# A change to a kernel

A Trainium2 kernel in Tile for eight cores. Each change is traced through the code before it is run; then its result is given, and at the end why.

## The inputs

From the reference program:

~~~python
kernel_name = 'mk_decoder_postln_d1_seqx_r4_370b8a'
~~~

The reference program's inputs, by name, type and shape, before any split over the cores:

~~~text
x: bfloat16 [2, 512, 1024]
ctx_4096: bfloat16 [2, 1024, 1024]
L0_attn_w_q: bfloat16 [1024, 4096]
L0_attn_w_k: bfloat16 [1024, 1024]
L0_attn_w_v: bfloat16 [1024, 1024]
L0_attn_w_o: bfloat16 [4096, 1024]
L0_attn_w_lq: bfloat16 [1024, 256]
L0_attn_w_lk: bfloat16 [256, 4096]
L0_attn_w_lv: bfloat16 [1024, 4096]
L0_attn_w_lo: bfloat16 [4096, 1024]
L0_xattn_x1_scale: bfloat16 [1]
L0_xattn_x1_zp: bfloat16 [1]
L0_xattn_x2_scale: bfloat16 [1]
L0_xattn_x2_zp: bfloat16 [1]
L0_ffn_weight: bfloat16 [1024, 1024]
~~~

## The kernel

This version passes the check below.

~~~python
import numpy as np
import ml_dtypes
import concourse.bass as bass
import concourse.tile as tile
from concourse import mybir
BF = mybir.dt.bfloat16
F32 = mybir.dt.float32
ALU = mybir.AluOpType
ACTF = mybir.ActivationFunctionType
AX = mybir.AxisListType
MAGIC = 12582912.0
GROUPS = [list(range(8))]
ALL = ("core_a", "core_b", "hbm")
def input_shard_spec():
    return {
        "ctx_4096": ("core_a", None, None),
        "L0_attn_w_q": (None, ALL),
        "L0_attn_w_k": (None, ALL),
        "L0_attn_w_v": (None, ALL),
        "L0_attn_w_o": (ALL, None),
        "L0_attn_w_lk": (None, ALL),
        "L0_attn_w_lv": (None, ALL),
        "L0_attn_w_lo": (ALL, None),
    }
def _constants():
    bf = ml_dtypes.bfloat16
    ident = np.eye(128, dtype=np.float32)
    i = np.arange(128)
    mask = np.where(i[None, :] > i[:, None], -1e30, 0.0).astype(np.float32)
    sel = np.zeros((128, 8, 128), np.float32)
    for r in range(8):
        for p in range(16):
            for tu in range(8):
                sel[r * 16 + p, tu, tu * 16 + p] = 1.0
    perm = ident[(i + 64) % 128]
    inv = 1.0 / 10000.0 ** (np.arange(0, 128, 2, dtype=np.float32) / 128.0)
    fr = np.outer(np.arange(512, dtype=np.float32), inv)
    emb = np.concatenate([fr, fr], -1).T
    cos = np.cos(emb)
    sin = np.sin(emb)
    sin[:64] *= -1.0
    sc = 1.0 / np.sqrt(128.0)
    rope = np.stack([cos * sc, sin * sc, cos, sin], 1)
    cst = np.concatenate(
        [ident, mask, perm, sel.reshape(128, 1024), rope.reshape(128, 2048)], 1
    )
    return cst.astype(np.float32).astype(bf)
def kernel(tc: tile.TileContext, ins: dict, outs: list) -> None:
    nc = tc.nc
    out = outs[0]
    x = ins["x"]
    cst_d = nc.inline_tensor(_constants(), name="cst")
    pid = nc.gpsimd.partition_id()
    import contextlib
    with contextlib.ExitStack() as st:
        cp = st.enter_context(tc.tile_pool(name="const", bufs=1))
        wk = st.enter_context(tc.tile_pool(name="work", bufs=2))
        ps = st.enter_context(tc.tile_pool(name="psum", bufs=2, space=bass.MemoryType.PSUM))
        def one(shape, name, dt=BF, tag=None):
            return cp.tile(shape, dt, name=name, tag=tag or name, bufs=1)
        cst = one([128, 384], "cst_sb")
        ident = cst[:, 0:128]
        mask = cst[:, 128:256]
        perm = cst[:, 256:384]
        nc.sync.dma_start(out=cst[:], in_=cst_d[:, 0:384])
        xs = [[one([128, 1024], f"x{b}_{i}") for i in range(4)] for b in range(2)]
        for i in range(4):
            eng = nc.sync if i % 2 else nc.scalar
            eng.dma_start(out=xs[0][i][:], in_=x[0, i * 128 : (i + 1) * 128, :])
        wkk = one([128, 8, 128], "wkk")
        nc.scalar.dma_start(out=wkk[:], in_=ins["L0_attn_w_k"].rearrange("(k p) n -> p k n", p=128))
        xown = one([128, 1024], "xown")
        xv = x.rearrange("b (tu c p) d -> b c tu p d", c=4, p=16)
        nc.gpsimd.dma_start(
            out=xown[:],
            in_=xv[bass.ds(pid // 4, 1), bass.ds(pid % 4, 1), :, :, :].rearrange("b c tu p d -> (b c tu) p d"),
        )
        scl_b = one([128, 4], "sclb")
        for i, n in enumerate(["L0_xattn_x1_scale", "L0_xattn_x1_zp", "L0_xattn_x2_scale", "L0_xattn_x2_zp"]):
            nc.gpsimd.dma_start(out=scl_b[:, i : i + 1], in_=ins[n][:].partition_broadcast(128))
        wq = one([128, 8, 512], "wq")
        wqr = ins["L0_attn_w_q"].rearrange("(k p) n -> p k n", p=128)
        nc.sync.dma_start(out=wq[:, :, 0:256], in_=wqr[:, :, 0:256])
        nc.scalar.dma_start(out=wq[:, :, 256:512], in_=wqr[:, :, 256:512])
        rope = one([128, 4, 512], "rope")
        nc.sync.dma_start(out=rope[:], in_=cst_d[:, 1408:3456].rearrange("p (a n) -> p a n", a=4))
        wlq = one([128, 8, 256], "wlq")
        nc.sync.dma_start(out=wlq[:], in_=ins["L0_attn_w_lq"].rearrange("(k p) n -> p k n", p=128))
        wv = one([128, 8, 128], "wv")
        nc.sync.dma_start(out=wv[:], in_=ins["L0_attn_w_v"].rearrange("(k p) n -> p k n", p=128))
        wlv = one([128, 8, 512], "wlv")
        nc.sync.dma_start(out=wlv[:], in_=ins["L0_attn_w_lv"].rearrange("(k p) n -> p k n", p=128))
        wlk = one([128, 2, 512], "wlk")
        nc.sync.dma_start(out=wlk[:], in_=ins["L0_attn_w_lk"].rearrange("(k p) n -> p k n", p=128))
        for i in range(4):
            nc.sync.dma_start(out=xs[1][i][:], in_=x[1, i * 128 : (i + 1) * 128, :])
        wo = one([128, 8, 1024], "wo")
        for i, n in enumerate(["L0_attn_w_o", "L0_attn_w_lo"]):
            wr = ins[n].rearrange("(k p) n -> p k n", p=128)
            for j in range(2):
                nc.sync.dma_start(out=wo[:, 4 * i + 2 * j : 4 * i + 2 * j + 2, :], in_=wr[:, 2 * j : 2 * j + 2, :])
        sel = one([128, 8, 128], "sel")
        nc.sync.dma_start(out=sel[:], in_=cst_d[:, 384:1408].rearrange("p (a m) -> p a m", a=8))
        lqmine = one([128, 2, 128], "lqmine")
        lqall = one([128, 8, 256], "lqall")
        xT = [one([128, 8, 512], f"xT{b}") for b in range(2)]
        qT = [one([128, 4, 512], f"qT{b}") for b in range(2)]
        kT = [one([128, 512], f"kT{b}") for b in range(2)]
        lkT = [one([128, 4, 512], f"lkT{b}") for b in range(2)]
        vv = [one([128, 4, 128], f"v{b}") for b in range(2)]
        lvv = [one([128, 4, 512], f"lv{b}") for b in range(2)]
        aT = [one([128, 8, 2, 2, 64], f"aT{t}") for t in range(4)]
        recv = [one([128, 2, 1024], f"rc{t}") for t in range(4)]
        coll_scope = contextlib.ExitStack()
        coll = coll_scope.enter_context(
            tc.collective(
                replica_groups=GROUPS,
                shared_outs=[lqall[:]] + [r[:] for r in recv],
                sems=5,
            )
        )
        sems = coll.sems
        def transpose_into(dst, src):
            pt = ps.tile([128, 8, 128], BF, name="xp", tag="pp")
            for k in range(8):
                nc.tensor.transpose(pt[:, k, :], src[:, k * 128 : (k + 1) * 128], ident)
            nc.vector.tensor_copy(out=dst, in_=pt[:])
        def mm_acc(o, pairs):
            n = len(pairs)
            for i, (l, r) in enumerate(pairs):
                nc.tensor.matmul(o, lhsT=l, rhs=r, start=i == 0, stop=i == n - 1)
        def own_lq():
            xoT = one([128, 8, 128], "xoT")
            transpose_into(xoT[:], xown)
            for m in range(2):
                pp = ps.tile([128, 512], F32, name="pp", tag="pp")
                mm_acc(pp[:, 0:128], [(wlq[:, k, m * 128 : (m + 1) * 128], xoT[:, k, :]) for k in range(8)])
                nc.vector.tensor_copy(out=lqmine[:, m, :], in_=pp[:, 0:128])
            inc = coll.remote_dma_broadcast_einops(
                lqall[:], lqmine[:].rearrange("p m n -> p (m n)"), remote_sem=sems[0], repeat="R p f -> S p R f"
            )
            coll.wait_inc(sems[0], inc, acquire=[lqall[:]])
        def rope_out(dst, pp, scaled, b):
            raw = wk.tile([128, 512], BF, name="raw", tag="raw", bufs=4)
            t1 = wk.tile([128, 512], BF, name="t1", tag="t1", bufs=3)
            t2 = wk.tile([128, 512], BF, name="t2", tag="t2", bufs=3)
            nc.scalar.copy(out=raw[:], in_=pp)
            if b == 0:
                sw = ps.tile([128, 512], F32, name="swp", tag="pv", bufs=1)
                nc.tensor.matmul(sw[:], lhsT=perm, rhs=raw[:], start=True, stop=True)
            else:
                sw = wk.tile([128, 512], BF, name="sw", tag="sw", bufs=3)
                nc.sync.dma_start(out=sw[0:64, :], in_=raw[64:128, :])
                nc.sync.dma_start(out=sw[64:128, :], in_=raw[0:64, :])
            c = 0 if scaled else 2
            (nc.vector if b == 0 else nc.gpsimd).tensor_mul(out=t1[:], in0=raw[:], in1=rope[:, c, :])
            nc.vector.tensor_mul(out=t2[:], in0=sw[:], in1=rope[:, c + 1, :])
            nc.vector.tensor_add(out=dst, in0=t1[:], in1=t2[:])
        def transpose_x(b):
            for i in range(4):
                transpose_into(xT[b][:, :, i * 128 : (i + 1) * 128], xs[b][i])
        def proj_k(b):
            pp = ps.tile([128, 512], F32, name="pp", tag="pp")
            mm_acc(pp[:], [(wkk[:, k, :], xT[b][:, k, :]) for k in range(8)])
            rope_out(kT[b][:], pp[:], False, b)
        def proj_q(b, h):
            pp = ps.tile([128, 512], F32, name="pp", tag="pp")
            mm_acc(pp[:], [(wq[:, k, h * 128 : (h + 1) * 128], xT[b][:, k, :]) for k in range(8)])
            rope_out(qT[b][:, h, :], pp[:], True, b)
        def proj_v(b):
            pv = ps.tile([128, 4, 128], F32, name="pp", tag="pp")
            for i in range(4):
                mm_acc(pv[:, i, :], [(xT[b][:, k, i * 128 : (i + 1) * 128], wv[:, k, :]) for k in range(8)])
            nc.scalar.copy(out=vv[b][:], in_=pv[:])
        def proj_lv(b, i):
            pp = ps.tile([128, 512], F32, name="pp", tag="pp")
            mm_acc(pp[:], [(xT[b][:, k, i * 128 : (i + 1) * 128], wlv[:, k, :]) for k in range(8)])
            nc.scalar.copy(out=lvv[b][:, i, :], in_=pp[:])
        def latent_k(b):
            lqv = lqall[:, 4 * b : 4 * b + 4, :].rearrange("p c (m tu q) -> p m tu c q", m=2, tu=8)
            for h in range(4):
                pp = ps.tile([128, 512], F32, name="pp", tag="pp")
                mm_acc(pp[:], [(wlk[:, m, h * 128 : (h + 1) * 128], lqv[:, m]) for m in range(2)])
                rope_out(lkT[b][:, h, :], pp[:], False, b)
        def attention(b, t):
            n = (t + 1) * 128
            for hp in range(2):
                pv = ps.tile([128, 2, 2, 128], F32, name="pv", tag="pv", bufs=1)
                for hh in range(2):
                    h = hp * 2 + hh
                    s = ps.tile([128, 2, 512], F32, name="s", tag="s", bufs=2)
                    qt = qT[b][:, h, t * 128 : (t + 1) * 128]
                    for y in range(2):
                        kk = kT[b][:, 0:n] if y == 0 else lkT[b][:, h, 0:n]
                        nc.tensor.matmul(s[:, y, 0:n], lhsT=qt, rhs=kk, start=True, stop=False)
                        nc.tensor.matmul(s[:, y, t * 128 : n], lhsT=ident, rhs=mask, start=False, stop=True)
                    nm = wk.tile([128, 2], F32, name="nm", tag="nm", bufs=4)
                    nc.vector.tensor_reduce(out=nm[:], in_=s[:, :, 0:n], axis=AX.X, op=ALU.max, negate=True)
                    p = wk.tile([128, 2, 512], BF, name="p", tag="p", bufs=3)
                    sm = wk.tile([128, 2], F32, name="sm", tag="sm", bufs=4)
                    rs = wk.tile([128, 2], F32, name="rs", tag="rs", bufs=4)
                    for y in range(2):
                        nc.scalar.activation(
                            out=p[:, y, 0:n], in_=s[:, y, 0:n], func=ACTF.Exp,
                            bias=nm[:, y : y + 1], scale=1.0, accum_out=sm[:, y : y + 1],
                        )
                    nc.vector.reciprocal(out=rs[:], in_=sm[:])
                    for y in range(2):
                        nc.vector.tensor_scalar(
                            out=p[:, y, 0:n], in0=p[:, y, 0:n], scalar1=rs[:, y : y + 1], scalar2=None, op0=ALU.mult
                        )
                    pt = ps.tile([128, 2, 512], BF, name="tp", tag="pt", bufs=1)
                    for y in range(2):
                        for j in range(t + 1):
                            nc.tensor.transpose(
                                pt[:, y, j * 128 : (j + 1) * 128], p[:, y, j * 128 : (j + 1) * 128], ident
                            )
                    pts = wk.tile([128, 2, 512], BF, name="pts", tag="pts", bufs=3)
                    nc.vector.tensor_copy(out=pts[:, :, 0:n], in_=pt[:, :, 0:n])
                    for y in range(2):
                        mm_acc(
                            pv[:, y, hh, :],
                            [
                                (
                                    vv[b][:, j, :] if y == 0 else lvv[b][:, j, h * 128 : (h + 1) * 128],
                                    pts[:, y, j * 128 : (j + 1) * 128],
                                )
                                for j in range(t + 1)
                            ],
                        )
                for y in range(2):
                    nc.scalar.copy(
                        out=aT[t][:, 4 * y + 2 * hp : 4 * y + 2 * hp + 2, :, b, :],
                        in_=pv[:, y].rearrange("p h (u q) -> p h u q", u=2),
                    )
        def oproj(t):
            os_ = wk.tile([128, 2, 1024], BF, name="os", tag="os", bufs=2)
            for u in range(2):
                for nh in range(2):
                    pp = ps.tile([128, 512], F32, name="pp", tag="pp")
                    mm_acc(
                        pp[:],
                        [
                            (aT[t][:, k, u].rearrange("p b q -> p (b q)"), wo[:, k, nh * 512 : (nh + 1) * 512])
                            for k in range(8)
                        ],
                    )
                    nc.scalar.copy(out=os_[:, u, nh * 512 : (nh + 1) * 512], in_=pp[:])
            inc = coll.remote_dma_broadcast_einops(
                recv[t][:], os_[:], remote_sem=sems[1 + t], rearrange="R (S p) u n -> S (R p) u n"
            )
            coll.wait_inc(sems[1 + t], inc, acquire=[recv[t][:]])
        transpose_x(0)
        proj_k(0)
        for h in range(4):
            proj_q(0, h)
        own_lq()
        proj_v(0)
        for i in range(4):
            proj_lv(0, i)
        latent_k(0)
        transpose_x(1)
        attention(0, 0)
        proj_k(1)
        proj_q(1, 0)
        proj_q(1, 1)
        attention(0, 1)
        proj_q(1, 2)
        proj_q(1, 3)
        latent_k(1)
        attention(0, 2)
        proj_v(1)
        proj_lv(1, 0)
        proj_lv(1, 1)
        attention(0, 3)
        proj_lv(1, 2)
        proj_lv(1, 3)
        attention(1, 3)
        oproj(3)
        ctx = [one([128, 4, 1024], "ctx0", tag="xT1"), one([128, 4, 1024], "ctx1", tag="wq")]
        cr = ins["ctx_4096"][0].rearrange("(k p) n -> p k n", p=128)
        for k in range(8):
            nc.gpsimd.dma_start(out=ctx[k // 4][:, k % 4, :], in_=cr[:, k, :])
        wfh = [one([128, 4, 1024], "wf0", tag="xT0"), one([128, 4, 1024], "wf1", tag="wlv")]
        wfr = ins["L0_ffn_weight"].rearrange("(k p) n -> p k n", p=128)
        for k in range(8):
            nc.gpsimd.dma_start(out=wfh[k // 4][:, k % 4, :], in_=wfr[:, k, :])
        scl = one([128, 4], "scl", F32, tag="lqmine")
        nc.vector.tensor_copy(out=scl[:], in_=scl_b[:])
        rcs = one([128, 2], "rcs", F32)
        nc.vector.reciprocal(out=rcs[:, 0:1], in_=scl[:, 0:1])
        nc.vector.reciprocal(out=rcs[:, 1:2], in_=scl[:, 2:3])
        s12 = one([128, 1], "s12", F32)
        nc.vector.scalar_tensor_tensor(
            out=s12[:], in0=scl[:, 0:1], scalar=-1.0, in1=scl[:, 2:3], op0=ALU.mult, op1=ALU.mult
        )
        c255 = one([128, 1], "c255", F32)
        nc.gpsimd.memset(c255[:], 255.0)
        def quant_ctx(k):
            ck = ctx[k // 4][:, k % 4, :]
            a = wk.tile([128, 1024], F32, name="qa", tag="qa", bufs=2)
            nc.scalar.activation(out=a[:], in_=ck, func=ACTF.Relu, scale=rcs[:, 1:2], bias=scl[:, 3:4])
            nc.scalar.activation(out=a[:], in_=a[:], func=ACTF.Relu, scale=-1.0, bias=c255[:])
            nc.gpsimd.tensor_scalar(
                out=a[:], in0=a[:], scalar1=1.0, scalar2=MAGIC + 1.0, op0=ALU.mult, op1=ALU.add
            )
            nc.gpsimd.tensor_scalar(
                out=a[:], in0=a[:], scalar1=1.0, scalar2=-(MAGIC + 256.0), op0=ALU.mult, op1=ALU.add
            )
            nc.gpsimd.tensor_scalar(
                out=ck, in0=a[:], scalar1=1.0, scalar2=scl[:, 3:4], op0=ALU.mult, op1=ALU.add
            )
        q2 = ctx
        for k in range(4):
            quant_ctx(k)
        attention(1, 2)
        oproj(2)
        wm8 = one([128, 8], "wm8", F32)
        for k in range(8):
            nc.vector.tensor_reduce(
                out=wm8[:, k : k + 1], in_=wfh[k // 4][:, k % 4, :], axis=AX.X, op=ALU.max, apply_absolute_value=True
            )
        wm = one([128, 1], "wm", F32)
        nc.vector.tensor_reduce(out=wm[:], in_=wm8[:], axis=AX.X, op=ALU.max)
        identf = one([128, 128], "identf", F32)
        nc.gpsimd.tensor_copy(out=identf[:], in_=ident)
        onesr = one([1, 128], "onesr", F32)
        nc.gpsimd.memset(onesr[:], 1.0)
        pw = ps.tile([128, 512], F32, name="pp", tag="pp")
        nc.tensor.transpose(pw[0:1, 0:128], wm[:], identf[:])
        wm1 = one([1, 1], "wm1", F32)
        nc.vector.tensor_reduce(out=wm1[:], in_=pw[0:1, 0:128], axis=AX.X, op=ALU.max)
        pw2 = ps.tile([128, 512], F32, name="pp", tag="pp")
        nc.tensor.matmul(pw2[:, 0:1], lhsT=onesr[:], rhs=wm1[:], start=True, stop=True)
        ws = one([128, 2], "ws", F32)
        nc.vector.tensor_scalar(out=ws[:, 1:2], in0=pw2[:, 0:1], scalar1=1e-12, scalar2=1.0 / 448.0, op0=ALU.max, op1=ALU.mult)
        nc.vector.reciprocal(out=ws[:, 0:1], in_=ws[:, 1:2])
        attention(1, 1)
        oproj(1)
        for k in range(4, 8):
            quant_ctx(k)
        for w in wfh:
            nc.vector.tensor_scalar(
                out=w[:], in0=w[:], scalar1=ws[:, 0:1], scalar2=448.0, op0=ALU.mult, op1=ALU.min
            )
            nc.vector.tensor_scalar(out=w[:], in0=w[:], scalar1=-448.0, scalar2=None, op0=ALU.max)
        attention(1, 0)
        oproj(0)
        eps = one([128, 1], "eps", F32)
        nc.gpsimd.memset(eps[:], 1e-5)
        def ln_stats(src):
            stt = wk.tile([128, 2, 6], F32, name="bns", tag="bns", bufs=2)
            for j in range(2):
                nc.vector.bn_stats(out=stt[:, j, :], in_=src[:, j, :])
            mv = wk.tile([128, 2], F32, name="mv", tag="mv", bufs=2)
            nc.vector.bn_aggr(out=mv[:], in_=stt[:])
            r = wk.tile([128, 2], F32, name="rstd", tag="rstd", bufs=2)
            nc.scalar.activation(out=r[:, 0:1], in_=mv[:, 1:2], func=ACTF.Sqrt, bias=eps[:], scale=1.0)
            nc.vector.reciprocal(out=r[:, 0:1], in_=r[:, 0:1])
            nc.vector.scalar_tensor_tensor(
                out=r[:, 1:2], in0=mv[:, 0:1], scalar=-1.0, in1=r[:, 0:1], op0=ALU.mult, op1=ALU.mult
            )
            return r
        y = ps.tile([128, 2, 512], F32, name="s", tag="s", bufs=2)
        for j in range(2):
            pairs = [(ident, xown[:, j * 512 : (j + 1) * 512])]
            for t in range(3, -1, -1):
                for u in range(2):
                    pairs.append((sel[:, 2 * t + u, :], recv[t][:, u, j * 512 : (j + 1) * 512]))
            mm_acc(y[:, j, :], pairs)
        r1 = ln_stats(y)
        x1 = one([128, 2, 512], "x1f", F32, tag="qT0")
        rq = one([128, 2], "rq", F32)
        nc.vector.tensor_mul(out=rq[:], in0=r1[:], in1=rcs[:, 0:1].to_broadcast([128, 2]))
        nc.vector.tensor_add(out=rq[:, 1:2], in0=rq[:, 1:2], in1=scl[:, 1:2])
        q1 = one([128, 2, 512], "q1", tag="wkk")
        qf = one([128, 2, 512], "qf", F32, tag="qT1")
        for j in range(2):
            nc.scalar.activation(out=qf[:, j, :], in_=y[:, j, :], func=ACTF.Identity, scale=rq[:, 0:1], bias=rq[:, 1:2])
            nc.vector.tensor_scalar(out=qf[:, j, :], in0=qf[:, j, :], scalar1=0.0, scalar2=MAGIC, op0=ALU.max, op1=ALU.add)
            nc.vector.tensor_scalar(
                out=q1[:, j, :], in0=qf[:, j, :], scalar1=MAGIC + 255.0, scalar2=MAGIC, op0=ALU.min, op1=ALU.subtract
            )
        for j in range(2):
            nc.scalar.activation(out=x1[:, j, :], in_=y[:, j, :], func=ACTF.Identity, scale=r1[:, 0:1], bias=r1[:, 1:2])
        q1T = one([128, 8, 128], "q1T", tag="wv")
        pt = ps.tile([128, 8, 128], BF, name="tp", tag="pt", bufs=1)
        for k in range(8):
            nc.tensor.transpose(pt[:, k, :], q1[:].rearrange("p a n -> p (a n)")[:, k * 128 : (k + 1) * 128], ident)
        nc.vector.tensor_scalar(out=q1T[:], in0=pt[:], scalar1=scl[:, 1:2], scalar2=None, op0=ALU.subtract)
        y2p = ps.tile([128, 2, 512], F32, name="s", tag="s", bufs=2)
        y2 = one([128, 2, 512], "y2", F32, tag="lkT0")
        for j in range(2):
            mm_acc(y2p[:, j, :], [(q1T[:, k, :], q2[k // 4][:, k % 4, j * 512 : (j + 1) * 512]) for k in range(8)])
            nc.vector.scalar_tensor_tensor(
                out=y2[:, j, :], in0=y2p[:, j, :], scalar=s12[:, 0:1], in1=x1[:, j, :], op0=ALU.mult, op1=ALU.add
            )
        r2 = ln_stats(y2)
        x2 = one([128, 2, 512], "x2", F32, tag="lkT1")
        nc.scalar.activation(out=x2[:], in_=y2[:], func=ACTF.Identity, scale=r2[:, 0:1], bias=r2[:, 1:2])
        xm = one([128, 4], "xm", F32)
        nc.vector.tensor_reduce(out=xm[:, 0:1], in_=x2[:], axis=AX.XY, op=ALU.max, apply_absolute_value=True)
        nc.vector.tensor_scalar(out=xm[:, 1:2], in0=xm[:, 0:1], scalar1=1e-12, scalar2=1.0 / 448.0, op0=ALU.max, op1=ALU.mult)
        nc.vector.reciprocal(out=xm[:, 2:3], in_=xm[:, 1:2])
        nc.vector.tensor_mul(out=xm[:, 3:4], in0=xm[:, 1:2], in1=ws[:, 1:2])
        xq = one([128, 2, 512], "xq", tag="wlk")
        nc.vector.tensor_scalar(out=xq[:], in0=x2[:], scalar1=xm[:, 2:3], scalar2=448.0, op0=ALU.mult, op1=ALU.min)
        xqT = one([128, 8, 128], "xqT", tag="xoT")
        pt = ps.tile([128, 8, 128], BF, name="tp", tag="pt", bufs=1)
        for k in range(8):
            nc.tensor.transpose(pt[:, k, :], xq[:].rearrange("p a n -> p (a n)")[:, k * 128 : (k + 1) * 128], ident)
        nc.vector.tensor_scalar(out=xqT[:], in0=pt[:], scalar1=-448.0, scalar2=None, op0=ALU.max)
        y3p = ps.tile([128, 2, 512], F32, name="s", tag="s", bufs=2)
        y3 = one([128, 2, 512], "y3", F32, tag="lv0")
        for j in range(2):
            mm_acc(y3p[:, j, :], [(xqT[:, k, :], wfh[k // 4][:, k % 4, j * 512 : (j + 1) * 512]) for k in range(8)])
            nc.vector.scalar_tensor_tensor(
                out=y3[:, j, :], in0=y3p[:, j, :], scalar=xm[:, 3:4], in1=x2[:, j, :], op0=ALU.mult, op1=ALU.add
            )
        r3 = ln_stats(y3)
        fin = one([128, 1024], "fin", tag="wkk")
        nc.scalar.activation(
            out=fin[:], in_=y3[:].rearrange("p a n -> p (a n)"), func=ACTF.Identity, scale=r3[:, 0:1], bias=r3[:, 1:2]
        )
        coll_scope.close()
        gath = one([128, 8, 1024], "gath", tag="wo")
        with tc.collective(replica_groups=GROUPS, shared_outs=[gath[:]], sems=1) as c2:
            inc = c2.remote_dma_broadcast_einops(gath[:], fin[:], remote_sem=c2.sems[0], repeat="R p n -> S p R n")
            c2.wait_inc(c2.sems[0], inc, acquire=[gath[:]])
        ov = out.rearrange("b (tu c p) d -> tu b p c d", c=4, p=16)
        for tu in range(8):
            for b in range(2):
                eng = nc.sync if b == 0 else nc.scalar
                eng.dma_start(out=ov[tu, b], in_=gath[tu * 16 : tu * 16 + 16, 4 * b : 4 * b + 4, :])
~~~

## The check

Each version is built for the chip and then run in the instruction-level simulator with its race detector on. The run must end, and the outputs must be finite and agree with the reference within bounds. A version can fail by a data race, a semaphore race, a deadlock, NaN or inf, wrong values, a read of memory that it has not written, or a refusal by the build. The simulator fills memory that was never written with NaN and refuses most reads of bytes that still belong to an earlier tile. Tile gives a tile its slot at its first write; tiles of one tag take their slots in the order in which the code first writes them, while other ready work may be reordered; a deadlock over slots is found when the kernel is built.

## Change 1, to the kernel above

~~~diff
--- before.py
+++ after.py
@@ -3,6 +3,7 @@
 import concourse.bass as bass
 import concourse.tile as tile
 from concourse import mybir
+from concourse.libnrt import PhysicalAddress, get_dma_mask_from_physical, logical_to_physical_core_id
 BF = mybir.dt.bfloat16
 F32 = mybir.dt.float32
 ALU = mybir.AluOpType
@@ -110,13 +111,13 @@
         vv = [one([128, 4, 128], f"v{b}") for b in range(2)]
         lvv = [one([128, 4, 512], f"lv{b}") for b in range(2)]
         aT = [one([128, 8, 2, 2, 64], f"aT{t}") for t in range(4)]
-        recv = [one([128, 2, 1024], f"rc{t}") for t in range(4)]
+        recv = [[one([128, 1024], f"rc{t}_{u}") for u in range(2)] for t in range(4)]
         coll_scope = contextlib.ExitStack()
         coll = coll_scope.enter_context(
             tc.collective(
                 replica_groups=GROUPS,
-                shared_outs=[lqall[:]] + [r[:] for r in recv],
-                sems=5,
+                shared_outs=[lqall[:]] + [r[:] for rt in recv for r in rt],
+                sems=9,
             )
         )
         sems = coll.sems
@@ -234,8 +235,8 @@
                         in_=pv[:, y].rearrange("p h (u q) -> p h u q", u=2),
                     )
         def oproj(t):
-            os_ = wk.tile([128, 2, 1024], BF, name="os", tag="os", bufs=2)
             for u in range(2):
+                os_ = wk.tile([128, 1024], BF, name="os", tag="os", bufs=3)
                 for nh in range(2):
                     pp = ps.tile([128, 512], F32, name="pp", tag="pp")
                     mm_acc(
@@ -245,11 +246,17 @@
                             for k in range(8)
                         ],
                     )
-                    nc.scalar.copy(out=os_[:, u, nh * 512 : (nh + 1) * 512], in_=pp[:])
-            inc = coll.remote_dma_broadcast_einops(
-                recv[t][:], os_[:], remote_sem=sems[1 + t], rearrange="R (S p) u n -> S (R p) u n"
-            )
-            coll.wait_inc(sems[1 + t], inc, acquire=[recv[t][:]])
+                    dst = os_[:, nh * 512 : (nh + 1) * 512]
+                    if t == 0 and nh == 1:
+                        nc.vector.tensor_copy(out=dst, in_=pp[:])
+                    else:
+                        nc.scalar.copy(out=dst, in_=pp[:])
+                sem = sems[1 + 2 * t + u]
+                inc = coll.remote_dma_broadcast_einops(
+                    recv[t][u][:], os_[:], remote_sem=sem, rearrange="R (S p) n -> S (R p) n"
+                )
+                coll.wait_inc(sem, inc, acquire=[recv[t][u][:]])
+            return os_
         transpose_x(0)
         proj_k(0)
         for h in range(4):
@@ -345,88 +352,146 @@
             )
             nc.vector.tensor_scalar(out=w[:], in0=w[:], scalar1=-448.0, scalar2=None, op0=ALU.max)
         attention(1, 0)
-        oproj(0)
+        yy = [ps.tile([128, 2, 512], F32, name="s", tag="s", bufs=2) for j in range(2)]
+        y = [t_[:, 0, :] for t_ in yy]
+        for j in range(2):
+            c = slice(j * 512, (j + 1) * 512)
+            nc.tensor.matmul(y[j], lhsT=ident, rhs=xown[:, c], start=True, stop=False)
+            for t in range(3, 0, -1):
+                for u in range(2):
+                    nc.tensor.matmul(y[j], lhsT=sel[:, 2 * t + u, :], rhs=recv[t][u][:, c], start=False, stop=False)
+        os_last = oproj(0)
         eps = one([128, 1], "eps", F32)
         nc.gpsimd.memset(eps[:], 1e-5)
-        def ln_stats(src):
-            stt = wk.tile([128, 2, 6], F32, name="bns", tag="bns", bufs=2)
-            for j in range(2):
-                nc.vector.bn_stats(out=stt[:, j, :], in_=src[:, j, :])
+        def keep_warm(n, lhsT, rhs):
+            scr = ps.tile([128, 512], F32, name="scr", tag="pp")
+            for i in range(n):
+                nc.tensor.matmul(scr[:], lhsT=lhsT, rhs=rhs, start=True, stop=True)
+        def ln_stats(src, stt):
             mv = wk.tile([128, 2], F32, name="mv", tag="mv", bufs=2)
             nc.vector.bn_aggr(out=mv[:], in_=stt[:])
             r = wk.tile([128, 2], F32, name="rstd", tag="rstd", bufs=2)
             nc.scalar.activation(out=r[:, 0:1], in_=mv[:, 1:2], func=ACTF.Sqrt, bias=eps[:], scale=1.0)
             nc.vector.reciprocal(out=r[:, 0:1], in_=r[:, 0:1])
+            return mv, r
+        def neg_mean_r(mv, r):
             nc.vector.scalar_tensor_tensor(
                 out=r[:, 1:2], in0=mv[:, 0:1], scalar=-1.0, in1=r[:, 0:1], op0=ALU.mult, op1=ALU.mult
             )
-            return r
-        y = ps.tile([128, 2, 512], F32, name="s", tag="s", bufs=2)
-        for j in range(2):
-            pairs = [(ident, xown[:, j * 512 : (j + 1) * 512])]
-            for t in range(3, -1, -1):
-                for u in range(2):
-                    pairs.append((sel[:, 2 * t + u, :], recv[t][:, u, j * 512 : (j + 1) * 512]))
-            mm_acc(y[:, j, :], pairs)
-        r1 = ln_stats(y)
-        x1 = one([128, 2, 512], "x1f", F32, tag="qT0")
-        rq = one([128, 2], "rq", F32)
-        nc.vector.tensor_mul(out=rq[:], in0=r1[:], in1=rcs[:, 0:1].to_broadcast([128, 2]))
-        nc.vector.tensor_add(out=rq[:, 1:2], in0=rq[:, 1:2], in1=scl[:, 1:2])
-        q1 = one([128, 2, 512], "q1", tag="wkk")
-        qf = one([128, 2, 512], "qf", F32, tag="qT1")
-        for j in range(2):
-            nc.scalar.activation(out=qf[:, j, :], in_=y[:, j, :], func=ACTF.Identity, scale=rq[:, 0:1], bias=rq[:, 1:2])
-            nc.vector.tensor_scalar(out=qf[:, j, :], in0=qf[:, j, :], scalar1=0.0, scalar2=MAGIC, op0=ALU.max, op1=ALU.add)
-            nc.vector.tensor_scalar(
-                out=q1[:, j, :], in0=qf[:, j, :], scalar1=MAGIC + 255.0, scalar2=MAGIC, op0=ALU.min, op1=ALU.subtract
-            )
-        for j in range(2):
-            nc.scalar.activation(out=x1[:, j, :], in_=y[:, j, :], func=ACTF.Identity, scale=r1[:, 0:1], bias=r1[:, 1:2])
-        q1T = one([128, 8, 128], "q1T", tag="wv")
-        pt = ps.tile([128, 8, 128], BF, name="tp", tag="pt", bufs=1)
-        for k in range(8):
-            nc.tensor.transpose(pt[:, k, :], q1[:].rearrange("p a n -> p (a n)")[:, k * 128 : (k + 1) * 128], ident)
-        nc.vector.tensor_scalar(out=q1T[:], in0=pt[:], scalar1=scl[:, 1:2], scalar2=None, op0=ALU.subtract)
-        y2p = ps.tile([128, 2, 512], F32, name="s", tag="s", bufs=2)
-        y2 = one([128, 2, 512], "y2", F32, tag="lkT0")
-        for j in range(2):
-            mm_acc(y2p[:, j, :], [(q1T[:, k, :], q2[k // 4][:, k % 4, j * 512 : (j + 1) * 512]) for k in range(8)])
+        def bns():
+            return wk.tile([128, 2, 6], F32, name="bns", tag="bns", bufs=2)
+        half = [slice(0, 512), slice(512, 1024)]
+        keep_warm(8, ident, os_last[:, 512:1024])
+        for u in range(2):
+            for j in range(2):
+                nc.tensor.matmul(y[j], lhsT=sel[:, u, :], rhs=recv[0][u][:, half[j]], start=False, stop=u == 1)
+        keep_warm(10, ident, recv[0][1][:, 0:512])
+        st1 = bns()
+        for j in range(2):
+            nc.vector.bn_stats(out=st1[:, j, :], in_=y[j])
+        mv1, r1 = ln_stats(y, st1)
+        rq = one([128, 3], "rq", F32)
+        nc.vector.tensor_mul(out=rq[:, 0:1], in0=r1[:, 0:1], in1=rcs[:, 0:1])
+        nc.vector.scalar_tensor_tensor(
+            out=rq[:, 1:2], in0=r1[:, 0:1], scalar=-1.0, in1=rcs[:, 0:1], op0=ALU.mult, op1=ALU.mult
+        )
+        nc.vector.scalar_tensor_tensor(
+            out=rq[:, 2:3], in0=mv1[:, 0:1], scalar=rq[:, 1:2], in1=scl[:, 1:2], op0=ALU.mult, op1=ALU.add
+        )
+        neg_mean_r(mv1, r1)
+        q1 = [one([128, 512], f"q1{j}", tag=f"rc3_{j}") for j in range(2)]
+        qf = [one([128, 512], f"qf{j}", F32, tag=f"rc2_{j}") for j in range(2)]
+        q1T = [one([128, 4, 128], f"q1T{j}", tag=f"rc1_{j}") for j in range(2)]
+        x1 = [one([128, 512], f"x1f{j}", F32, tag=f"x1_{j}") for j in range(2)]
+        for j in range(2):
+            nc.scalar.activation(out=qf[j][:], in_=y[j], func=ACTF.Relu, scale=rq[:, 0:1], bias=rq[:, 2:3])
+        for j in range(2):
+            nc.vector.tensor_scalar(out=qf[j][:], in0=qf[j][:], scalar1=255.0, scalar2=MAGIC, op0=ALU.min, op1=ALU.add)
+            nc.vector.tensor_scalar(out=q1[j][:], in0=qf[j][:], scalar1=MAGIC, scalar2=None, op0=ALU.subtract)
+        for j in range(2):
+            nc.scalar.activation(out=x1[j][:], in_=y[j], func=ACTF.Identity, scale=r1[:, 0:1], bias=r1[:, 1:2])
+        def transposed(dst, src, j, op, scalar):
+            pt = ps.tile([128, 4, 128], BF, name="tp", tag="pt" if j == 0 else "pv", bufs=1)
+            for k in range(4):
+                nc.tensor.transpose(pt[:, k, :], src[:, k * 128 : (k + 1) * 128], ident)
+            nc.vector.tensor_scalar(out=dst[:], in0=pt[:], scalar1=scalar, scalar2=None, op0=op)
+        def matmul_1024(lhs, rhs):
+            o = [ps.tile([128, 2, 512], F32, name="s", tag="s", bufs=2) for n in range(2)]
+            o = [t_[:, 0, :] for t_ in o]
+            order = [(0, 0), (1, 0), (0, 1), (1, 1)]
+            for n, jh in order:
+                for k in range(4):
+                    nc.tensor.matmul(
+                        o[n], lhsT=lhs[jh][:, k, :], rhs=rhs[jh][:, k, half[n]],
+                        start=jh == 0 and k == 0, stop=jh == 1 and k == 3,
+                    )
+            return o
+        for j in range(2):
+            transposed(q1T[j], q1[j], j, ALU.subtract, scl[:, 1:2])
+        y2p = matmul_1024(q1T, q2)
+        keep_warm(16, q1T[1][:, 3, :], q2[1][:, 3, 0:512])
+        y2 = [one([128, 512], f"y2{j}", F32, tag=f"x1_{2 + j}") for j in range(2)]
+        st2 = bns()
+        for j in range(2):
             nc.vector.scalar_tensor_tensor(
-                out=y2[:, j, :], in0=y2p[:, j, :], scalar=s12[:, 0:1], in1=x1[:, j, :], op0=ALU.mult, op1=ALU.add
-            )
-        r2 = ln_stats(y2)
-        x2 = one([128, 2, 512], "x2", F32, tag="lkT1")
-        nc.scalar.activation(out=x2[:], in_=y2[:], func=ACTF.Identity, scale=r2[:, 0:1], bias=r2[:, 1:2])
-        xm = one([128, 4], "xm", F32)
-        nc.vector.tensor_reduce(out=xm[:, 0:1], in_=x2[:], axis=AX.XY, op=ALU.max, apply_absolute_value=True)
+                out=y2[j][:], in0=y2p[j], scalar=s12[:, 0:1], in1=x1[j][:], op0=ALU.mult, op1=ALU.add
+            )
+            nc.vector.bn_stats(out=st2[:, j, :], in_=y2[j][:])
+        mv2, r2 = ln_stats(y2, st2)
+        neg_mean_r(mv2, r2)
+        x2 = [one([128, 512], f"x2{j}", F32, tag=f"rc2_{j}") for j in range(2)]
+        nc.scalar.activation(out=x2[0][:], in_=y2[0][:], func=ACTF.Identity, scale=r2[:, 0:1], bias=r2[:, 1:2])
+        nc.vector.tensor_scalar(
+            out=x2[1][:], in0=y2[1][:], scalar1=r2[:, 0:1], scalar2=r2[:, 1:2], op0=ALU.mult, op1=ALU.add
+        )
+        xm = one([128, 8], "xm", F32)
+        for j in (1, 0):
+            nc.vector.tensor_reduce(
+                out=xm[:, 4 + j : 5 + j], in_=x2[j][:], axis=AX.X, op=ALU.max, apply_absolute_value=True
+            )
+        nc.vector.tensor_tensor(out=xm[:, 0:1], in0=xm[:, 4:5], in1=xm[:, 5:6], op=ALU.max)
         nc.vector.tensor_scalar(out=xm[:, 1:2], in0=xm[:, 0:1], scalar1=1e-12, scalar2=1.0 / 448.0, op0=ALU.max, op1=ALU.mult)
         nc.vector.reciprocal(out=xm[:, 2:3], in_=xm[:, 1:2])
         nc.vector.tensor_mul(out=xm[:, 3:4], in0=xm[:, 1:2], in1=ws[:, 1:2])
-        xq = one([128, 2, 512], "xq", tag="wlk")
-        nc.vector.tensor_scalar(out=xq[:], in0=x2[:], scalar1=xm[:, 2:3], scalar2=448.0, op0=ALU.mult, op1=ALU.min)
-        xqT = one([128, 8, 128], "xqT", tag="xoT")
-        pt = ps.tile([128, 8, 128], BF, name="tp", tag="pt", bufs=1)
-        for k in range(8):
-            nc.tensor.transpose(pt[:, k, :], xq[:].rearrange("p a n -> p (a n)")[:, k * 128 : (k + 1) * 128], ident)
-        nc.vector.tensor_scalar(out=xqT[:], in0=pt[:], scalar1=-448.0, scalar2=None, op0=ALU.max)
-        y3p = ps.tile([128, 2, 512], F32, name="s", tag="s", bufs=2)
-        y3 = one([128, 2, 512], "y3", F32, tag="lv0")
-        for j in range(2):
-            mm_acc(y3p[:, j, :], [(xqT[:, k, :], wfh[k // 4][:, k % 4, j * 512 : (j + 1) * 512]) for k in range(8)])
+        xq = [one([128, 512], f"xq{j}", tag=f"rc3_{j}") for j in range(2)]
+        xqT = [one([128, 4, 128], f"xqT{j}", tag=f"rc1_{j}") for j in range(2)]
+        for j in range(2):
+            nc.vector.tensor_scalar(
+                out=xq[j][:], in0=x2[j][:], scalar1=xm[:, 2:3], scalar2=448.0, op0=ALU.mult, op1=ALU.min
+            )
+        for j in range(2):
+            transposed(xqT[j], xq[j], j, ALU.max, -448.0)
+        y3p = matmul_1024(xqT, wfh)
+        y3 = [one([128, 512], f"y3{j}", F32, tag=f"x1_{j}") for j in range(2)]
+        st3 = bns()
+        for j in range(2):
             nc.vector.scalar_tensor_tensor(
-                out=y3[:, j, :], in0=y3p[:, j, :], scalar=xm[:, 3:4], in1=x2[:, j, :], op0=ALU.mult, op1=ALU.add
-            )
-        r3 = ln_stats(y3)
-        fin = one([128, 1024], "fin", tag="wkk")
+                out=y3[j][:], in0=y3p[j], scalar=xm[:, 3:4], in1=x2[j][:], op0=ALU.mult, op1=ALU.add
+            )
+            nc.vector.bn_stats(out=st3[:, j, :], in_=y3[j][:])
+        mv3, r3 = ln_stats(y3, st3)
+        neg_mean_r(mv3, r3)
+        fin = one([128, 1024], "fin", tag="x0_0")
         nc.scalar.activation(
-            out=fin[:], in_=y3[:].rearrange("p a n -> p (a n)"), func=ACTF.Identity, scale=r3[:, 0:1], bias=r3[:, 1:2]
+            out=fin[:, half[0]], in_=y3[0][:], func=ACTF.Identity, scale=r3[:, 0:1], bias=r3[:, 1:2]
+        )
+        nc.vector.tensor_scalar(
+            out=fin[:, half[1]], in0=y3[1][:], scalar1=r3[:, 0:1], scalar2=r3[:, 1:2], op0=ALU.mult, op1=ALU.add
         )
         coll_scope.close()
         gath = one([128, 8, 1024], "gath", tag="wo")
         with tc.collective(replica_groups=GROUPS, shared_outs=[gath[:]], sems=1) as c2:
-            inc = c2.remote_dma_broadcast_einops(gath[:], fin[:], remote_sem=c2.sems[0], repeat="R p n -> S p R n")
-            c2.wait_inc(c2.sems[0], inc, acquire=[gath[:]])
+            for arm in tc.SwitchCoreId([mybir.EngineType.Pool]):
+                rank = arm.logical % 8
+                dst = logical_to_physical_core_id(arm.logical - rank, arm.node_id_4, trn_type="TRN2")
+                pa = PhysicalAddress.from_phys(dst, node_id=arm.node_id_4)
+                mask = get_dma_mask_from_physical(int(arm) % 128, dst)
+                c2.remote_dma(
+                    gath[:, rank, :], fin[:], remote_sem=c2.sems[0],
+                    pid=pa.pnc, routing_id=pa.rid, dma_engine_mask=mask,
+                )
+                if rank == 0:
+                    c2.wait_inc(c2.sems[0], 8 * bin(mask).count("1"), acquire=[gath[:]])
         ov = out.rearrange("b (tu c p) d -> tu b p c d", c=4, p=16)
         for tu in range(8):
             for b in range(2):
~~~

### Trace

1. Hunks in order.
 - Import of `PhysicalAddress`, `get_dma_mask_from_physical` and `logical_to_physical_core_id`.
 - `recv` becomes eight `[128, 1024]` tiles, tags `rc{t}_{u}`; `sems` goes from 5 to 9.
 - `oproj`: `os_` is allocated per u, bufs=3; one send and one `wait_inc` per (t, u) on `sems[1 + 2 * t + u]`; two copies move to VectorE.
 - Tail: `y` becomes two tiles of tag `s`, opened before `oproj(0)`; `keep_warm` writes tag `pp`; the LN, quant and matmul stages are split in halves on tags `rc1_*`, `rc2_*`, `rc3_*`, `x1_*`, `x0_0`, and on PSUM tags `pt` and `pv`.
 - Final gather: the broadcast becomes a `remote_dma` per core under `tc.SwitchCoreId`, with one wait under `if rank == 0`.

2. Semaphores of the first collective. `sems[0]` serves `lqall`. For t=3, u=0 and 1 the indices are 7 and 8; t=2 gives 5 and 6; t=0 gives 1 and 2. Nine semaphores are declared, so the maximum index 8 fits and none is shared between two transfers. Each wait acquires its own `recv[t][u][:]`.

3. Shapes in `oproj`. `os_` is `[128, 1024]`, and `"R (S p) n -> S (R p) n"` is the old pattern without u. With S=8, p=16, row R*16+p of the receiver holds the piece from R, which is the row layout that `sel[r * 16 + p, tu, tu * 16 + p]` expects, with tu = 2t+u. The old os ring took 2*4096 = 8192 bytes and the new one takes 3*2048 = 6144; recv stays at 16384 bytes. Space shrinks slightly.

4. PSUM. Tag pp has 2 banks, s has 2 slots of 2 banks, pv 1 and pt 1: eight, unchanged. Does holding both s slots across `oproj(0)` block anything? `oproj(0)` uses only `pp`, and `attention(1, 0)` was written earlier. The y matmuls need `recv[3..1]`, which peers send before reaching this point, so no cycle of cores arises here.

5. Accumulation of `y[j]`. It starts with `start=True` on `ident`/`xown`, then six matmuls for t=3..1 with start False, then u=0 and u=1 for t=0, with `stop=u == 1`. Each y[j] lies in the first bank of its own slot. The Trainium skill's PSUM page says that a `first_mm` clears the written bits of its whole 2 KiB bank; `keep_warm` starts groups in between, but in a `pp` bank, so the open sums keep their bits.

6. `keep_warm`. `os_last` is the u=1 tile of t=0, with columns 512 to 1023 written by the VectorE copy. `recv[0][1]` has been acquired. `q1T[1]` and `q2[1]` are written. `scr` is never read, and both pp slots return after their last access. Nothing is consumed wrongly.

7. Quantisation values. rq0 = r/s1; rq1 = -r/s1; rq2 = mean*rq1 + zp. Relu(y*rq0 + rq2), then min 255, then plus MAGIC written as fp32, then minus MAGIC. Clipping at the integers 0 and 255 before rounding equals clipping afterwards. `rq` has three columns, all written before use. The result matches the old chain.

8. Reuse of slots. `q1` on rc3_j comes after the y matmuls read recv[3]; `qf` on rc2_j and `q1T` on rc1_j likewise. Then x2 takes rc2_j after qf, xq takes rc3_j after q1, xqT takes rc1_j after q1T. `x1` takes x1_0 and x1_1; y2 takes x1_2 and x1_3; y3 takes x1_j after x1 was read. Sizes: 512 fp32 = 2048 bytes against 1024 bf16 = 2048. Could a peer still write into rc2 while `coll` is open? Its only write was counted by `coll.wait_inc(sem, ...)` before the read. What closing the scope does with shared outs is not printed.

9. `matmul_1024`. Order (n, jh) is (0,0), (1,0), (0,1), (1,1). o[0] starts at jh=0, k=0 and ends at jh=1, k=3; o[1] likewise. `lhs[jh][:, k]` carries global k = 4*jh+k, and so does `q2[jh][:, k]`. The o tiles need y[0] and y[1] released; the last readers are the x1 activations, which depend on no later tile. The transposes use tags `pt` and `pv`, 1024 bytes each, and are evacuated at once.

10. Second and third stages. `xm[:, 4:6]` holds the two maxima, then columns 0, 1, 2, 3 follow, all written before being read. The operands of each VectorE instruction include at most one PSUM tensor. `fin` gets half 0 from ScalarE and half 1 from VectorE; its slot x0_0 was last read in `transpose_x(0)`.

11. The gather, traced by rank. `dst` comes from `arm.logical - rank`. For rank 0 it is core 0 of the group; for rank 3, 3-3 = 0; for rank 7, 7-7 = 0. All eight sends go to rank 0's `gath[:, rank, :]`. The old call had `repeat="R p n -> S p R n"`, which gave every core all eight pieces.

12. Who writes `gath` on ranks 1 to 7? No `remote_dma` names them as destination, and no local instruction writes `gath`. The wait with `acquire=[gath[:]]` is under `if rank == 0`. Yet the closing loop is not conditional: on every core `eng.dma_start(out=ov[tu, b], in_=gath[tu * 16 : tu * 16 + 16, ...])` runs for 8*2 trips. First trip on rank 1: partitions 0 to 15, slots 0 to 3, 4096 elements per row.

13. What lies there? `gath` has tag `wo`, 8*1024*2 = 16384 bytes, the same slot as the output weights. On ranks 1 to 7 the last writes were the `wo` loads. So the read meets bytes of an earlier tile, which the simulator refuses. If it did not, those cores would emit weights, and only a comparison confined to rank 0 would excuse that; the comparison's scope is not printed.

14. The wait count on rank 0 is `8 * bin(mask).count("1")`, where mask is rank 0's mask to itself, while each sender picks its own by `get_dma_mask_from_physical(int(arm) % 128, dst)`. Equal counts for all eight senders are needed; that function is not shown, and no fault can be asserted.

15. Weighing. Steps 2 to 10 close on printed lines. The gather leaves `gath` unwritten on seven cores which then read it on every schedule, so that outranks the unseen mask count. Doubt remains over whether entering the collective gives `gath` its ownership and whether other cores' outputs count at all. The forecast is a refused read of the earlier tile's bytes in the output DMAs of ranks 1 to 7.

Verdict before the run: it reads memory that it has not written, or goes out of bounds (chance of passing: 42 in 100).

### Result

The version read memory that it had not written, or went out of bounds.

~~~text
concourse.bass_interp.WorkerFailure: Worker process crashed during simulation: 4 (exit code 1), 7 (exit code 1)
Worker 4 raised RuntimeError: Attempt to read data for sbuf tensor gath_2154 (id: 337) accessed memory that's potentially conflicting with
- wo_145 (line 61, id: 24)
(The other workers' errors are in this exception's `raised`, and on stderr.)
~~~

## Trying a fix

Steps 12 and 13 found this fault: worker 4 is one of the ranks that no `remote_dma` names, so `gath_2154` there still holds the bytes of `wo_145` when the unconditional output loop reads it. Putting that loop in rank 0's arm keeps the gather to one core.

~~~diff
--- before.py
+++ after.py
@@ -493,7 +493,8 @@
                 if rank == 0:
                     c2.wait_inc(c2.sems[0], 8 * bin(mask).count("1"), acquire=[gath[:]])
-        ov = out.rearrange("b (tu c p) d -> tu b p c d", c=4, p=16)
-        for tu in range(8):
-            for b in range(2):
-                eng = nc.sync if b == 0 else nc.scalar
-                eng.dma_start(out=ov[tu, b], in_=gath[tu * 16 : tu * 16 + 16, 4 * b : 4 * b + 4, :])
+                    ov = out.rearrange("b (tu c p) d -> tu b p c d", c=4, p=16)
+                    for tu in range(8):
+                        for b in range(2):
+                            nc.gpsimd.dma_start(
+                                out=ov[tu, b], in_=gath[tu * 16 : tu * 16 + 16, 4 * b : 4 * b + 4, :]
+                            )
~~~

Only rank 0 now reads `gath`, inside the arm that announces the count and acquires the tile, and the Pool queue issues the stores because the switch names only that engine. Ranks 1 to 7 leave `out` unwritten, which fails if their outputs are compared. The senders' mask counts may also differ from rank 0's own, a fault that the refused read could have hidden. A pass is somewhat more likely than not. Chance of passing: 62 in 100.

The patched version deadlocked.

~~~text
concourse.bass_interp.DeadlockException: Deadlock detected!
 Core 0 deadlocked waiting for Sem97 (barrier_Pool_Activation_PE_DVE_SP_release), sem=0 is_ge 1 in instruction I-6937
 Core 0 deadlocked waiting for Sem97 (barrier_Pool_Activation_PE_DVE_SP_release), sem=0 is_ge 1 in instruction I-6939
~~~

### A second try, on top of the first

The first fault is gone: no read of `gath_2154` is refused, and a fault that it may have hidden now shows. Both lines name core 0, at I-6937 and I-6939, where Sem97, the release of a barrier of all five engines, stays at 0 and needs 1. The message does not name the engine that holds it back. Likely it is Pool: its stores in rank 0's arm wait for `8 * bin(mask).count("1")`, whose `mask` is that of core 0 to itself, while each of the eight senders picks its own. One sender with fewer engines can leave the sum short for ever. A repair has to supply a count that matches the increments and a `gath` written wherever it is read. The broadcast returns its own `inc`, 2 from each of 8 senders, 16 on every core, and fills all ranks. It replaces the gather lines alone, and the output loop returns to all cores.

~~~diff
--- before.py
+++ after.py
@@ -482,19 +482,9 @@
         gath = one([128, 8, 1024], "gath", tag="wo")
         with tc.collective(replica_groups=GROUPS, shared_outs=[gath[:]], sems=1) as c2:
-            for arm in tc.SwitchCoreId([mybir.EngineType.Pool]):
-                rank = arm.logical % 8
-                dst = logical_to_physical_core_id(arm.logical - rank, arm.node_id_4, trn_type="TRN2")
-                pa = PhysicalAddress.from_phys(dst, node_id=arm.node_id_4)
-                mask = get_dma_mask_from_physical(int(arm) % 128, dst)
-                c2.remote_dma(
-                    gath[:, rank, :], fin[:], remote_sem=c2.sems[0],
-                    pid=pa.pnc, routing_id=pa.rid, dma_engine_mask=mask,
-                )
-                if rank == 0:
-                    c2.wait_inc(c2.sems[0], 8 * bin(mask).count("1"), acquire=[gath[:]])
-                    ov = out.rearrange("b (tu c p) d -> tu b p c d", c=4, p=16)
-                    for tu in range(8):
-                        for b in range(2):
-                            nc.gpsimd.dma_start(
-                                out=ov[tu, b], in_=gath[tu * 16 : tu * 16 + 16, 4 * b : 4 * b + 4, :]
-                            )
+            inc = c2.remote_dma_broadcast_einops(gath[:], fin[:], remote_sem=c2.sems[0], repeat="R p n -> S p R n")
+            c2.wait_inc(c2.sems[0], inc, acquire=[gath[:]])
+        ov = out.rearrange("b (tu c p) d -> tu b p c d", c=4, p=16)
+        for tu in range(8):
+            for b in range(2):
+                eng = nc.sync if b == 0 else nc.scalar
+                eng.dma_start(out=ov[tu, b], in_=gath[tu * 16 : tu * 16 + 16, 4 * b : 4 * b + 4, :])
~~~

Every core receives eight pieces and waits for the count that the call itself returned, so no count depends on a mask and no core reads an unwritten `gath`. These lines stand in the version that passed. The split receives, the early sums and the halved tail stay. What remains is a wrong value or a race in that tail, which steps 5 to 10 did not find, or a barrier that stuck for another reason. A pass is likely. Chance of passing: 87 in 100.

The patched version passed the check.

The run confirms that the change passes with the broadcast in place of the gather; it was not run on a chip. The patch cures the refused read, since every core's `gath` is filled before its output. It gives up the gather to one core, and the imports are left unused. It does not prove the mask count guilty of the deadlock: the sends, the count and the stores' place all changed at once.

## Why change 1 failed

The rule that decides the first fault is the check's own: most reads of bytes that still belong to an earlier tile are refused, the output DMAs' read of `gath` among them. Before the change, the broadcast with `repeat="R p n -> S p R n"` wrote all eight slots of `gath` on every core, and a `wait_inc` outside any arm acquired them, so the unconditional output loop was safe. On a chip the failing version's ranks 1 to 7 would likely just output stale weights (not run).

The deadlock came with the first try's patch. Its rule is that a wait for at least a count ends only if the increments that arrive reach that count, and for masks chosen by each sender that count is the sum over the senders. Eight times one mask's count equals that sum if the eight agree, and otherwise only by chance. No printed line shows whether they do, so a sum short of the announced count is likely and no more. `wait_inc` itself executes nothing here: the stores that read `gath`, and the end of the kernel, wait for the announced count. The stores moved into rank 0's arm are not excluded as the cause. The broadcast's returned `inc` avoids the question of the count, and the output loop back outside the arm avoids that of the stores.

The trace in hindsight. Steps 11 to 13 decided it, by the right cause. One sentence of step 14 is too strict: "Equal counts for all eight senders are needed". The wait needs only that the eight counts add up to the announced count. Step 14 rightly left the masks open, and the runs leave them open too. The doubt over whether entering the collective gives `gath` its ownership is settled: it does not. Whether the outputs of the other ranks are compared stays open, since the first try deadlocked and the patched version fills `gath` on every core.

To carry over. When a broadcast to all cores is narrowed to sends to one core, check every later unconditional read of the destination on the other cores, and who last wrote the slot it takes by its tag.
